# Semaphore thresholds and load order across the attention, weight-conversion and shared-expert phases, with a helper that isolates some waits

A Trainium2 kernel in raw Bass, reviewed for correctness before it was run.

## The reference

~~~python
import numpy as np
import jax
import jax.numpy as jnp
def _softmax(x, axis=-1):
    return jax.nn.softmax(x, axis=axis)
def _gelu(x):
    return jax.nn.gelu(x, approximate=True)
def _silu(x):
    return jax.nn.silu(x)
def _sigmoid(x):
    return jax.nn.sigmoid(x)
def _layernorm(x, axis=-1, eps=1e-05):
    m = jnp.mean(x, axis=axis, keepdims=True)
    v = jnp.var(x, axis=axis, keepdims=True)
    return (x - m) / jnp.sqrt(v + eps)
def _scatter_add(tgt, idx, src, axis=0):
    return tgt.at[idx].add(src)
def _segment_sum(src, seg, n):
    return jax.ops.segment_sum(src, seg, n)
kernel_name = 'mk_flamingo_gated_d1_seqx_r4_e49694'
def setup_inputs(seed: int=0):
    np.random.seed(seed)
    _w = jnp.asarray
    def _rec_inputs():
        import jax
        import jax.numpy as jnp
        _rk = jax.random.key(seed)
        x = -0.0002928 + 1 * jax.random.normal(jax.random.fold_in(_rk, 1), (16, 128, 256), jnp.float32)
        _lenS = 128 - jax.random.randint(jax.random.fold_in(_rk, 7), (16,), 0, max(1, 128 // 4) + 1, jnp.int32)
        _lenS2 = 128 - jax.random.randint(jax.random.fold_in(_rk, 8), (16,), 0, max(1, 128 // 4) + 1, jnp.int32)
        _ctx_1024P = jax.random.normal(jax.random.fold_in(_rk, 11), (16, 16, 256), jnp.float32)
        _ctx_1024c = jax.random.dirichlet(jax.random.fold_in(_rk, 511), 0.3 * jnp.ones((16,), jnp.float32), (16, 128))
        _ctx_1024t = jnp.einsum('bsk,bkd->bsd', _ctx_1024c, _ctx_1024P)
        _ctx_1024t = _ctx_1024t * jax.lax.rsqrt(jnp.mean(jnp.square(_ctx_1024t)) + 1e-12) * 0.953939
        ctx_1024 = -1.39393e-06 + 0.999914 * (_ctx_1024t + 0.3 * jax.random.normal(jax.random.fold_in(_rk, 611), (16, 128, 256), jnp.float32))
        fside_BxS2_0 = jax.random.uniform(jax.random.fold_in(_rk, 12), (16, 128), jnp.float32, 0.0, 0.999833)
        _g = jax.random.normal(jax.random.fold_in(_rk, 9001), (2, 1), jnp.float32)
        _g = jnp.sign(_g) * jnp.maximum(jnp.abs(_g), 1.0) + (_g == 0) * 1.0
        g_xattn = _g[0]
        g_ffn = _g[1]
        return (x, ctx_1024, fside_BxS2_0, g_xattn, g_ffn)
    x, ctx_1024, fside_BxS2_0, g_xattn, g_ffn = _rec_inputs()
    def _L0_xattn_setup():
        import jax, jax.numpy as jnp
        import numpy as np
        D_MODEL = 256
        NHEAD = 16
        HEAD_DIM = D_MODEL // NHEAD
        CLAMP_MIN = -0.2
        CLAMP_MAX = 0.2
        key = jax.random.key(seed)
        ks = jax.random.split(key, 16)
        B, T = (2, 512)
        s = 1.0 / np.sqrt(D_MODEL)
        inp = {'query': jax.random.normal(ks[0], (B, T, D_MODEL), jnp.float32), 'key': jax.random.normal(ks[1], (B, T, D_MODEL), jnp.float32), 'value': jax.random.normal(ks[2], (B, T, D_MODEL), jnp.float32), 'frac': jax.random.uniform(ks[3], (B, T), jnp.float32), 'Wq': jax.random.normal(ks[4], (D_MODEL, D_MODEL), jnp.float32) * s, 'bq': jnp.zeros((D_MODEL,), jnp.float32), 'Wk': jax.random.normal(ks[5], (D_MODEL, D_MODEL), jnp.float32) * s, 'bk': jnp.zeros((D_MODEL,), jnp.float32), 'Wv': jax.random.normal(ks[6], (D_MODEL, D_MODEL), jnp.float32) * s, 'bv': jnp.zeros((D_MODEL,), jnp.float32), 'Wo': jax.random.normal(ks[7], (D_MODEL, D_MODEL), jnp.float32) * s, 'bo': jnp.zeros((D_MODEL,), jnp.float32), 'alpha_pos': jax.random.normal(ks[8], (NHEAD,), jnp.float32) * 0.1, 'alpha_neg': jax.random.normal(ks[9], (NHEAD,), jnp.float32) * 0.1, 'gamma': jnp.float32(1.0), 'delta': jnp.float32(1.0)}
        return inp
    _L0_xattn_all = _L0_xattn_setup()
    _L0_xattn_in = {k: v for k, v in _L0_xattn_all.items() if k in ('Wq', 'bq', 'Wk', 'bk', 'Wv', 'bv', 'Wo', 'bo', 'alpha_pos', 'alpha_neg', 'gamma', 'delta')}
    del _L0_xattn_all
    def _L0_ffn_setup():
        import jax, jax.numpy as jnp
        import numpy as np
        B, S, DIM = (4, 512, 256)
        E, K, HID = (8, 2, 1024)
        key = jax.random.key(seed)
        ks = jax.random.split(key, 8)
        init = lambda k, sh: jax.random.normal(k, sh, jnp.float32) * 0.02
        return {'x': jax.random.normal(ks[0], (B, S, DIM), jnp.float32), 'gate_w': init(ks[1], (DIM, E)), 'gate_b': jnp.zeros((E,), jnp.float32), 'w1': init(ks[2], (E, DIM, HID)), 'b1': jnp.zeros((E, HID), jnp.float32), 'w2': init(ks[3], (E, HID, DIM)), 'b2': jnp.zeros((E, DIM), jnp.float32), 'ws1': init(ks[4], (DIM, HID)), 'bs1': jnp.zeros((HID,), jnp.float32), 'ws2': init(ks[5], (HID, DIM)), 'bs2': jnp.zeros((DIM,), jnp.float32)}
    _L0_ffn_all = _L0_ffn_setup()
    _L0_ffn_in = {k: v for k, v in _L0_ffn_all.items() if k in ('gate_w', 'gate_b', 'w1', 'b1', 'w2', 'b2', 'ws1', 'bs1', 'ws2', 'bs2')}
    del _L0_ffn_all
    return {'x': x, 'ctx_1024': ctx_1024, 'fside_BxS2_0': fside_BxS2_0, 'g_xattn': g_xattn, 'g_ffn': g_ffn, 'L0_xattn_Wq': _L0_xattn_in['Wq'], 'L0_xattn_bq': _L0_xattn_in['bq'], 'L0_xattn_Wk': _L0_xattn_in['Wk'], 'L0_xattn_bk': _L0_xattn_in['bk'], 'L0_xattn_Wv': _L0_xattn_in['Wv'], 'L0_xattn_bv': _L0_xattn_in['bv'], 'L0_xattn_Wo': _L0_xattn_in['Wo'], 'L0_xattn_bo': _L0_xattn_in['bo'], 'L0_xattn_alpha_pos': _L0_xattn_in['alpha_pos'], 'L0_xattn_alpha_neg': _L0_xattn_in['alpha_neg'], 'L0_xattn_gamma': _L0_xattn_in['gamma'], 'L0_xattn_delta': _L0_xattn_in['delta'], 'L0_ffn_gate_w': _L0_ffn_in['gate_w'], 'L0_ffn_gate_b': _L0_ffn_in['gate_b'], 'L0_ffn_w1': _L0_ffn_in['w1'], 'L0_ffn_b1': _L0_ffn_in['b1'], 'L0_ffn_w2': _L0_ffn_in['w2'], 'L0_ffn_b2': _L0_ffn_in['b2'], 'L0_ffn_ws1': _L0_ffn_in['ws1'], 'L0_ffn_bs1': _L0_ffn_in['bs1'], 'L0_ffn_ws2': _L0_ffn_in['ws2'], 'L0_ffn_bs2': _L0_ffn_in['bs2']}
def reference(x, ctx_1024, fside_BxS2_0, g_xattn, g_ffn, L0_xattn_Wq, L0_xattn_bq, L0_xattn_Wk, L0_xattn_bk, L0_xattn_Wv, L0_xattn_bv, L0_xattn_Wo, L0_xattn_bo, L0_xattn_alpha_pos, L0_xattn_alpha_neg, L0_xattn_gamma, L0_xattn_delta, L0_ffn_gate_w, L0_ffn_gate_b, L0_ffn_w1, L0_ffn_b1, L0_ffn_w2, L0_ffn_b2, L0_ffn_ws1, L0_ffn_bs1, L0_ffn_ws2, L0_ffn_bs2):
    import jax
    import jax.numpy as jnp
    def _L0_xattn_ref(query, key, value, frac, Wq, bq, Wk, bk, Wv, bv, Wo, bo, alpha_pos, alpha_neg, gamma, delta):
        import jax, jax.numpy as jnp
        import numpy as np
        D_MODEL = 256
        NHEAD = 16
        HEAD_DIM = D_MODEL // NHEAD
        CLAMP_MIN = -0.2
        CLAMP_MAX = 0.2
        B, T, _ = query.shape
        scale = HEAD_DIM ** (-0.5)
        def proj(x, W, b):
            y = x @ W.T + b
            return y.reshape(B, T, NHEAD, HEAD_DIM).transpose(0, 2, 1, 3)
        Q = proj(query, Wq, bq)
        K = proj(key, Wk, bk)
        V = proj(value, Wv, bv)
        logits = jnp.einsum('bhqd,bhkd->bhqk', Q, K) * scale
        D = jnp.clip(frac[:, None, :] - frac[:, :, None], CLAMP_MIN, CLAMP_MAX)
        D_pos = jnp.maximum(D, 0.0)
        D_neg = jnp.minimum(D, 0.0)
        ap = alpha_pos[None, :, None, None]
        an = alpha_neg[None, :, None, None]
        stoich_bias = ap * D_pos[:, None] + an * D_neg[:, None]
        attn = gamma * logits + delta * stoich_bias
        probs = jax.nn.softmax(attn, axis=-1)
        out = jnp.einsum('bhqk,bhkd->bhqd', probs, V)
        out = out.transpose(0, 2, 1, 3).reshape(B, T, D_MODEL)
        return out @ Wo.T + bo
    def _L0_ffn_ref(x, gate_w, gate_b, w1, b1, w2, b2, ws1, bs1, ws2, bs2):
        import jax, jax.numpy as jnp
        import numpy as np
        B, S, DIM = (4, 512, 256)
        E, K, HID = (8, 2, 1024)
        orig_shape = x.shape
        xf = x.reshape(-1, DIM)
        logits = xf @ gate_w + gate_b
        top_w, top_i = jax.lax.top_k(logits, K)
        gw = jax.nn.softmax(top_w, axis=-1).astype(xf.dtype)
        combine = (gw[:, :, None] * jax.nn.one_hot(top_i, E, dtype=xf.dtype)).sum(axis=1)
        out = jnp.zeros_like(xf)
        for e in range(E):
            h = jax.nn.gelu(xf @ w1[e] + b1[e], approximate=False)
            out = out + combine[:, e:e + 1] * (h @ w2[e] + b2[e])
        shared = jax.nn.gelu(xf @ ws1 + bs1, approximate=False) @ ws2 + bs2
        return (out + shared).reshape(orig_shape)
    x = x + jnp.tanh(g_xattn[0]) * _L0_xattn_ref(_layernorm(x, axis=-1), ctx_1024, ctx_1024, fside_BxS2_0, L0_xattn_Wq, L0_xattn_bq, L0_xattn_Wk, L0_xattn_bk, L0_xattn_Wv, L0_xattn_bv, L0_xattn_Wo, L0_xattn_bo, L0_xattn_alpha_pos, L0_xattn_alpha_neg, L0_xattn_gamma, L0_xattn_delta)
    x = x + jnp.tanh(g_ffn[0]) * _L0_ffn_ref(_layernorm(x, axis=-1), L0_ffn_gate_w, L0_ffn_gate_b, L0_ffn_w1, L0_ffn_b1, L0_ffn_w2, L0_ffn_b2, L0_ffn_ws1, L0_ffn_bs1, L0_ffn_ws2, L0_ffn_bs2)
    return x
_drawn_inputs = setup_inputs
def setup_inputs(seed=0):
    import zlib
    import numpy as np
    out = dict(_drawn_inputs(seed))
    spreads = {'L0_xattn_bq': (0.0, 0.373),
     'L0_xattn_bk': (0.0, 2.0),
     'L0_xattn_bv': (0.0, 0.1),
     'L0_xattn_bo': (0.0, 0.1),
     'L0_ffn_gate_b': (0.0, 0.1),
     'L0_ffn_b1': (0.0, 0.357),
     'L0_ffn_b2': (0.0, 0.1),
     'L0_ffn_bs1': (0.0, 0.281),
     'L0_ffn_bs2': (0.0, 0.1)}
    factors = {'fside_BxS2_0': 36.744, 'L0_xattn_alpha_pos': 45.449, 'L0_xattn_alpha_neg': 42.115}
    for name, (base, spread) in spreads.items():
        noise = np.random.default_rng([zlib.crc32(name.encode()), seed]).standard_normal(out[name].shape)
        drawn = base * np.exp(spread * noise) if base else spread * noise
        out[name] = jnp.asarray(drawn.astype(out[name].dtype))
    for name, factor in factors.items():
        out[name] = (out[name] * factor).astype(out[name].dtype)
    return out
~~~

## The kernel before

This version deadlocked:

~~~text
DeadlockException: Deadlock detected!
simulate(): machine quiescent with 25 timeline(s) still parked — deadlock:
  core 0 I-1545: parked on SemWait { wait: SyncWait { sync_type: semaphore, id: 135, ant_name: Some("pt_hi"), wait_mode: sem_ge_imm, wait_value: Some(5), wait_reg: None }, receive_overhead_ns: 11 }
  core 0 I-2992: parked on DeviceAcquire { device: Engine { engine: PE, component: WAIT_STAGE }, role: OTHER, parts: DeviceParts { mask: 65535, mode: 0 } }
  core 0 I-2992: parked on SemWait { wait: SyncWait { sync_type: semaphore, id: 140, ant_name: Some("oT_ready"), wait_mode: sem_ge_imm, wait_value: Some(1), wait_reg: None }, receive_overhead_ns: 29 }
  core 0 I-2993: parked on DeviceAcquire { device: Engine { engine: PE, component: WAIT_STAGE }, role: OTHER, parts: DeviceParts { mask: 65535, mode: 0 } }
  core 0 I-2995: parked on DeviceAcquire { device: Engine { engine: PE, component: WAIT_STAGE }, role: OTHER, parts: DeviceParts { mask: 65535, mode: 0 } }
  core 0 I-2996: parked on DeviceAcquire { device: Engine { engine: PE, component: WAIT_STAGE }, role: OTHER, parts: DeviceParts { mask: 65535, mode: 0 } }
  core 0 I-2997: parked on DeviceAcquire { device: Engine { engine: PE, component: WAIT_STAGE }, role: OTHER, parts: DeviceParts { mask: 65535, mode: 0 } }
  core 0 I-2998: parked on DeviceAcquire { device: Engine { engine: PE, component: WAIT_STAGE }, role: OTHER, parts: DeviceParts { mask: 65535, mode: 0 } }
[cut]
~~~

Parts that the change does not touch are left out, as marked.

~~~python
import concourse.bass as bass
from concourse import mybir
from contextlib import ExitStack
P = 128
B, T, D = 16, 128, 256
H, HD = 16, 16
E, HID = 8, 1024
N = B * T
DC = D // P
HC = HID // P
R = 4
HR = H // R
STEPS = B * R
PAIRS = B // 2
TOPK = 2
SLOTS = N * TOPK // P + E - 1
GROUPS = N // 512
CLAMP = 0.2
EPS = 1e-5
ROW = D + 2
WS = 2 * 2 * DC * HID
W1H, W1L, W2H, W2L = (k * DC * HID for k in range(4))
EARLY = 6
C_ID, C_UP = 0, P
C_EVEN, C_ODD, C_R0, C_R1, C_R01 = (2 * P + k for k in range(5))
C_IOTA = 2 * P + 5
C_TOK = C_IOTA + E
C_PAD = C_TOK + B
C_TILE = C_PAD + 1
C_N = C_TILE + SLOTS
K_BQ, K_BK, K_BV, K_FR = 0, DC, 2 * DC, 3 * DC
K_BS1 = K_FR + B
K_B1 = K_BS1 + HC
K_GW = K_B1 + E * HC
K_N = K_GW + DC * E
V_AP, V_AN, V_GAMMA, V_DELTA, V_GX, V_GF = 0, H, 2 * H, 2 * H + 1, 2 * H + 2, 2 * H + 3
V_GB = 2 * H + 4
V_BO = V_GB + E
V_BS2 = V_BO + D
V_N = V_BS2 + D
def head(r, j):
    return 8 * (j // 2) + 2 * r + j % 2
def build(nc, x, ctxT, frac, wproj, consts, cols, rows, b2, w1, w2, xs_dram, out):
    fp32, bf16 = mybir.dt.float32, mybir.dt.bfloat16
    i32, u32 = mybir.dt.int32, mybir.dt.uint32
    ALU, ACT, AX = mybir.AluOpType, mybir.ActivationFunctionType, mybir.AxisListType
    with ExitStack() as ctx:
        def sb(name, shape, dt=fp32):
            return ctx.enter_context(nc.sbuf_tensor(name, shape, dt))
        def sem(name):
            return ctx.enter_context(nc.semaphore(name))
        W = sb("W", [P, (1 + E) * WS], bf16)
# ... lines 53 to 142 left out
        bank = [ctx.enter_context(nc.psum_tensor(f"bank{k}", [P, 512], fp32)) for k in range(8)]
# ... lines 144 to 163 left out
        wd_ready, we_ready, sel_ready, rank_ps, routed = (sem("wd_ready"), sem("we_ready"), sem("sel_ready"),
                                                        sem("rank_ps"), sem("routed"))
        pay_ready = sem("pay_ready")
        dispatched = [sem(f"dispatched{k}") for k in range(2)]
        su_ps, sg_ready, sh_ready, sd_used, sy_ps, acc_ready = (sem("su_ps"), sem("sg_ready"), sem("sh_ready"),
                                                              sem("sd_used"), sem("sy_ps"), sem("acc_ready"))
        out_written = sem("out_written")
        xs_in = [sem(f"xs_in{k}") for k in range(2)]
        xsT_ps, xs_hi, xs_lo, ids_ready = sem("xsT_ps"), sem("xs_hi"), sem("xs_lo"), sem("ids_ready")
        b1_ready, up_ps, g_ready, h_ready, down_ps, y_ready = (sem("b1_ready"), sem("up_ps"), sem("g_ready"),
                                                               sem("h_ready"), sem("down_ps"), sem("y_ready"))
        added = [sem(f"added{k}") for k in range(2)]
        dpos_done, dneg_done, conv_hi = sem("dpos_done"), sem("dneg_done"), sem("conv_hi")
        vh_done, rs_done, st_done, sh_hi, h_hi, acc_half = (sem("vh_done"), sem("rs_done"), sem("st_done"),
                                                          sem("sh_hi"), sem("h_hi"), sem("acc_half"))
        def pairs(eng, body):
            body(0, 0)
            body(1, 1)
            with eng.Fori(1, PAIRS - 1) as i:
                body(2 * i, 0)
                body(2 * i + 1, 1)
            body(B - 2, 0)
            body(B - 1, 1)
        def tiles(eng, body):
            body(0, 0, True)
            body(1, 1, True)
            with eng.Fori(1, SLOTS // 2) as i:
                body(2 * i, 0, True)
                body(2 * i + 1, 1, True)
            body(SLOTS - 1, 0, False)
        def first(b, n=1):
            return isinstance(b, int) and b < n
        def last(b):
            return isinstance(b, int) and b == B - 1
        block = ctx.enter_context(nc.Block())
        @block.sync
        def _(sp):
            sp.dma_start(cst[:], consts).then_inc(ld_par, 16)
            sp.dma_start(col[:], cols).then_inc(ld_par, 16)
            sp.dma_start(row[:], rows.to_broadcast([P, V_N])).then_inc(ld_par, 16)
            for k in range(4):
                sp.dma_start(xres[:, k * 4 * D:(k + 1) * 4 * D].rearrange("p (b d) -> p b d", d=D),
                             x[4 * k:4 * k + 4].rearrange("b p d -> p b d")).then_inc(ld_x[k], 16)
            sp.dma_start(wp.rearrange("p (k d) -> p k d", d=D), wproj.rearrange("k (c p) d -> p (k c) d", p=P)).then_inc(ld_wp, 16)
            def load_seq(b, par):
                if not first(b, 2):
                    sp.wait_ge(v_ps, b - 1)
                    sp.wait_ge(d_ready, b - 1)
                sp.dma_start(cT[par].rearrange("p (c t) -> p c t", c=DC),
                             ctxT[:, :, bass.ds(b * T, T)].rearrange("c p t -> p c t")).then_inc(ld_ctx[par], 16)
                sp.dma_start(fr[par], frac[:, bass.ds(b * T, T)].to_broadcast([P, T])).then_inc(ld_ctx[par], 16)
            load_seq(0, 0)
            load_seq(1, 1)
            sp.dma_start(stage[:], b2.to_broadcast([P, E * D])).then_inc(ld_b2, 16)
            sp.wait_ge(pad_ready, 1)
            sp.dma_start(xs_dram.rearrange("(j p) d -> p j d", p=P),
                         padt.rearrange("p (o d) -> p o d", o=1).to_broadcast([P, SLOTS, ROW])).then_inc(pad_written, 16)
            sp.dma_start(out[N:N + P, :], padt[:, 0:D]).then_inc(pad_written, 16)
            def load_weights(s, half):
                for k in range(2):
                    if not (isinstance(s, int) and s == 0 and half == 0):
                        sp.wait_ge(converted, 4 * s + 2 * half + k - 1)
                    if half == 0:
                        sp.dma_start(stage[:, k * HID:(k + 1) * HID],
                                     w1[bass.ds(s * D + k * P, P), :]).then_inc(ld_st[k], 16)
                    else:
                        sp.dma_start(stage[:, k * HID:(k + 1) * HID].rearrange("p (c d) -> p c d", d=D),
                                     w2[bass.ds(s * HID + k * 4 * P, 4 * P), :]
                                     .rearrange("(c p) d -> p c d", p=P)).then_inc(ld_st[k], 16)
            sp.wait_ge(b2_done, 1)
            load_weights(0, 0)
            load_weights(0, 1)
            with sp.Fori(1, PAIRS) as i:
                load_seq(2 * i, 0)
                load_seq(2 * i + 1, 1)
                load_weights(i, 0)
                load_weights(i, 1)
            load_weights(PAIRS, 0)
            load_weights(PAIRS, 1)
            with sp.Fori(0, GROUPS) as g:
                sp.wait_ge(acc_ready, 4 * g + 4)
                sp.dma_start(out[bass.ds(g * 512, 512), :].rearrange("(t p) d -> p t d", p=P),
                             xres[:, bass.ds(g * 4 * D, 4 * D)].rearrange("p (t d) -> p t d", d=D)).then_inc(out_written, 16)
            for k in range(2):
                sp.wait_ge(dispatched[k], 16 * TOPK * B // 2)
            sp.wait_ge(converted, 4 * (1 + E))
            def load_tile(j, par):
                if not first(j, 2):
                    sp.wait_ge(xsT_ps, j - 1)
                    sp.wait_ge(ids_ready, j - 1)
                sp.dma_start(xs[par], xs_dram[bass.ds(j * P, P), :]).then_inc(xs_in[par], 16)
            load_tile(0, 0)
            load_tile(1, 1)
            with sp.Fori(1, SLOTS // 2) as i:
                load_tile(2 * i, 0)
                load_tile(2 * i + 1, 1)
            load_tile(SLOTS - 1, 0)
        @block.gpsimd
        def _(pool):
# ... lines 263 to 270 left out
            pool.wait_ge(pool_own, own[0])
            pool.wait_ge(ld_par, 48)
            nc.gpsimd.tensor_copy(padt[:, D + 1:D + 2], cst[:, C_PAD:C_PAD + 1]).then_inc(pad_ready, 1)
            pool.wait_ge(setup_act, 2)
# ... lines 275 to 278 left out
            nc.gpsimd.tensor_tensor(rstd1[:], rstd1[:], mhalf[:], ALU.pow).then_inc(ln1_rstd, 1)
            pool.wait_ge(setup_dve, 1)
            def seq(b, par):
                i = b // 2 if isinstance(b, int) else None
                if isinstance(b, int):
                    pool.wait_ge(ld_ctx[par], 32 * (i + 1))
                else:
                    pool.wait_ge(ld_ctx[par], 16 * (b - par) + 32)
                if not first(b):
                    pool.wait_ge(pb_ready, R * b)
                nc.gpsimd.tensor_tensor(dd, fr[par], col[:, bass.ds(K_FR + b, 1)].to_broadcast([P, T]), ALU.subtract).then_inc(d_ready, 1)
                pool.wait_ge(d_ready, b + 1)
                pool.wait_ge(ld_par, 48)
                nc.gpsimd.tensor_scalar(dpos, dd, 0.0, CLAMP, ALU.max, ALU.min).then_inc(dpos_done, 1)
                if not first(b, 2):
                    pool.wait_ge(biased, R * (b - 1))
                    pool.wait_ge(ld_par, 48)
                nc.gpsimd.tensor_scalar(dneg[par], dd, 0.0, -CLAMP, ALU.min, ALU.max).then_inc(dneg_done, 1)
                pool.wait_ge(dpos_done, b + 1)
                pool.wait_ge(setup_dve, 1)
                for r in range(R):
                    if not first(b):
                        pool.wait_ge(scored, R * b + r - 3)
                    pool.wait_ge(setup_dve, 1)
                    for j in range(HR):
                        h = head(r, j)
                        ins = nc.gpsimd.tensor_scalar(pb[r][:, j * T:(j + 1) * T], dpos, apd[:, h:h + 1], None, ALU.mult)
                    ins.then_inc(pb_ready, 1)
                pool.wait_ge(xh_ready, b + 1)
                xb = xres[:, bass.ds(b * D, D)]
                nc.gpsimd.tensor_tensor(xb, xb, bo_t, ALU.add).then_inc(xb_ready, 1)
            def convert(s, half):
                for k in range(2):
                    base = s * WS + (W2H if half else W1H) + k * HID
                    hi = W[:, bass.ds(base, HID)]
                    lo = W[:, bass.ds(base + DC * HID, HID)]
# ... lines 315 to 323 left out
            for par in range(2):
                both(par, par, 0)
            with pool.Fori(1, EARLY) as i:
                for par in range(2):
                    both(2 * i + par, par, i)
            with pool.Fori(EARLY, PAIRS) as i:
                for par in range(2):
                    both(2 * i + par, par)
# ... lines 332 to 335 left out
            nc.gpsimd.tensor_tensor(rstd2[:], rstd2[:], mhalf[:], ALU.pow).then_inc(ln2_rstd, 1)
            pool.wait_ge(x1_ready, B)
            with pool.Fori(EARLY, 1 + E) as s:
                convert(s, 0)
                convert(s, 1)
            pool.wait_ge(pad_written, 32)
            with pool.Fori(0, PAIRS) as i:
                for par in range(2):
                    b = 2 * i + par
                    pool.wait_ge(pay_ready, b + 1)
                    pool.wait_ge(pad_written, 32)
                    for k in range(TOPK):
                        nc.gpsimd.indirect_dma_start(
                            xs_dram, bass.IndirectOffsetOnAxis(place[:, par, k:k + 1], axis=0),
                            pay[:, par, k, :], None).then_inc(dispatched[par], 16)
            pool.wait_ge(out_written, 16 * GROUPS)
            def add_tile(j, par):
                pool.wait_ge(y_ready, j + 1)
                pool.wait_ge(ids_ready, j + 1)
                if not first(j):
                    pool.wait_ge(added[1 - par], 16 * ((j + 1) // 2) if isinstance(j, int) else 8 * (j + par))
                pool.wait_ge(out_written, 16 * GROUPS)
                nc.gpsimd.indirect_dma_start(
                    out, bass.IndirectOffsetOnAxis(idu[:, par, :], axis=0),
                    ysb[par], None, compute_op=ALU.add).then_inc(added[par], 16)
            add_tile(0, 0)
            add_tile(1, 1)
            with pool.Fori(1, SLOTS // 2) as i:
                add_tile(2 * i, 0)
                add_tile(2 * i + 1, 1)
            add_tile(SLOTS - 1, 0)
            pool.wait_ge(added[0], 16 * (SLOTS // 2 + 1))
            pool.wait_ge(added[1], 16 * (SLOTS // 2))
        @block.scalar
        def _(act):
            act.wait_ge(ld_par, 48)
            nc.scalar.activation(tgx[:], row[:, V_GX:V_GX + 1], ACT.Tanh).then_inc(setup_act, 1)
            nc.scalar.activation(tgf[:], row[:, V_GF:V_GF + 1], ACT.Tanh).then_inc(setup_act, 1)
            act.wait_ge(setup_dve, 1)
            def move_xhT(b):
                act.wait_ge(xhT_ps, b + 1)
                if not first(b):
                    act.wait_ge(v_ps, b)
                nc.scalar.activation(xhT, psM[:, 0:DC * T], ACT.Copy).then_inc(xhT_ready, 1)
            def move_q(b, par):
                act.wait_ge(qk_ps, b + 1)
                if not first(b, 2):
                    act.wait_ge(s_ps, R * (b - 1))
                for c in range(DC):
                    nc.scalar.activation(qT[par][:, c * T:(c + 1) * T], psQK[:, c * T:(c + 1) * T], ACT.Identity,
# ... lines 386 to 394 left out
            def high(n, k, wait_free):
                act.wait_ge(pt_ps, n + 1)
                if wait_free:
                    act.wait_ge(pv, n - 1)
                nc.scalar.activation(pth[k], psT[k][:], ACT.Copy).then_inc(pt_hi, 1)
            def exps(n, r, par):
                act.wait_ge(scored, n + 1)
                for j in range(HR):
                    q = r * HR + j
# ... lines 404 to 406 left out
            def move_oT(b):
                act.wait_ge(oT_ps, b + 1)
                if not first(b):
                    act.wait_ge(y_ps, b)
                for c in range(DC):
                    ins = nc.scalar.activation(oT[:, c * T:(c + 1) * T], psM[:, c * T:(c + 1) * T], ACT.Identity,
                                               bias=col[:, K_BV + c:K_BV + c + 1])
                ins.then_inc(oT_ready, 1)
            def seq(b, par):
                for r in range(R):
                    n = R * b + r
                    if not (first(b) and r == 0):
                        high(n - 1, (r - 1) % 2, not (first(b) and r < 3))
                    if r == 3 and not first(b):
                        move_oT(b - 1)
                    if r == 0 and not first(b, 2):
                        act.wait_ge(o_ready, b - 1)
                    exps(n, r, par)
                    if not last(b):
# ... lines 426 to 433 left out
            move_k(0, 0)
            pairs(act, seq)
            high(STEPS - 1, 1, True)
            move_oT(B - 1)
            def high2(b, par):
                act.wait_ge(x2T_ps, b + 1)
                nc.scalar.activation(xT2[:, 0:DC * N].rearrange("p (c n) -> p c n", c=DC)[:, :, bass.ds(b * T, T)],
                                     bank[6 + par][:, 0:DC * T].rearrange("p (c t) -> p c t", c=DC), ACT.Copy).then_inc(x2_hi, 1)
            with act.Fori(0, PAIRS) as i:
                high2(2 * i, 0)
                high2(2 * i + 1, 1)
            act.wait_ge(wd_ready, 1)
            nc.scalar.activation(ed[:], ed[:], ACT.Exp).then_inc(we_ready, 1)
            with act.Fori(0, GROUPS) as g:
                for c in range(HC):
                    act.wait_ge(su_ps, HC * g + c + 1)
                    if True:
                        act.wait_ge(sh_ready, HC * g + c + 1)
                    nc.scalar.activation(hbuf[:, c % 2, :], bank[c % 2][:], ACT.Gelu,
                                         bias=col[:, K_BS1 + c:K_BS1 + c + 1]).then_inc(sg_ready, 1)
            def high_tile(j, par):
                act.wait_ge(xsT_ps, j + 1)
                if not first(j, 2):
                    act.wait_ge(up_ps, 2 * (j - 1))
                nc.scalar.activation(xsT[par][:, 0:DC * P], bank[6 + par][:, 0:DC * P], ACT.Copy).then_inc(xs_hi, 1)
            def gelu_tile(j, par):
                act.wait_ge(b1_ready, j + 1)
                for half in range(2):
                    act.wait_ge(up_ps, 2 * j + half + 1)
                    if not first(j):
                        act.wait_ge(h_ready, 2 * (j - 1) + half + 1)
                    for c in range(4):
                        ins = nc.scalar.activation(hbuf[:, half, c * P:(c + 1) * P],
# ... lines 467 to 469 left out
            high_tile(0, 0)
            tiles(act, lambda j, par, more: (more and high_tile(j + 1, 1 - par), gelu_tile(j, par)))
        @block.vector
        def _(dve):
            own = [0]
            def link(ins):
                own[0] += 1
                ins.then_inc(dve_own, 1)
                dve.wait_ge(dve_own, own[0])
            dve.wait_ge(ld_par, 48)
            link(nc.vector.tensor_scalar(gs[:], row[:, V_GAMMA:V_GAMMA + 1], -(HD ** -0.5), None, ALU.mult))
            link(nc.vector.tensor_scalar(bqs[:], col[:, K_BQ:K_BQ + DC], gs[:, 0:1], None, ALU.mult))
# ... lines 482 to 489 left out
            link(nc.vector.memset(oneb[:], 1.0))
            nc.vector.tensor_copy(selb[:], cst[:, C_R01:C_R01 + 1].to_broadcast([P, P])).then_inc(setup_dve, 1)
            for b in range(B):
                if b % 4 == 0:
# ... lines 494 to 510 left out
            def bias(n, r, par, b):
# ... lines 512 to 516 left out
                for j in range(HR):
                    h = head(r, j)
                    ins = nc.vector.scalar_tensor_tensor(sc[r][:, j * T:(j + 1) * T], dneg[par], and_[:, h:h + 1],
                                                         psS[r % 2][:, j * T:(j + 1) * T], ALU.mult, ALU.add)
                ins.then_inc(biased, 1)
            def low(n, k, wait_free):
                dve.wait_ge(pt_hi, n + 1)
                if wait_free:
                    dve.wait_ge(pv, n - 1)
                nc.vector.tensor_tensor(ptl[k], psT[k][:], pth[k], ALU.subtract).then_inc(pt_lo, 1)
            def least(n, r, par, b):
                dve.wait_ge(pb_ready, n + 1)
                dve.wait_ge(biased, n + 1)
                if not first(b, 2):
                    dve.wait_ge(probs, n - 7)
                dve.wait_ge(setup_dve, 1)
                for j in range(HR):
                    s = sc[r][:, j * T:(j + 1) * T]
                    q = r * HR + j
                    ins = nc.vector.tensor_tensor_reduce(out=s, in0=s, in1=pb[r][:, j * T:(j + 1) * T], scale=1.0,
                                                         scalar=3.0e38, op0=ALU.add, op1=ALU.min, accum_out=mn[:, par, q:q + 1])
                ins.then_inc(scored, 1)
            def output(b, par):
                dve.wait_ge(pv, R * b + R)
                if not first(b):
# ... lines 542 to 547 left out
                        psO[:, c * P:(c + 1) * P].rearrange("p (r e d) -> p r e d", r=R, e=2),
                        rs[:].rearrange("p (r c e o) -> p c r e o", r=R, c=DC, o=1)[:, c].to_broadcast([P, R, 2, HD]),
                        ALU.mult)
                ins.then_inc(o_ready, 1)
            def residual(b):
                dve.wait_ge(y_ps, b + 1)
                dve.wait_ge(xb_ready, b + 1)
                xb = xres[:, bass.ds(b * D, D)]
                nc.vector.scalar_tensor_tensor(xb, psVY[:, D:2 * D], tgx[:, 0:1], xb, ALU.mult, ALU.add).then_inc(x1_ready, 1)
                dve.wait_ge(x1_ready, b + 1)
                dve.wait_ge(setup_dve, 1)
                nc.vector.bn_stats(st6[:, bass.ds(b, 1), :].rearrange("p b k -> p (b k)"), xb).then_inc(st_done, 1)
            def seq(b, par):
                if not last(b):
                    norm1(b + 1)
                for r in range(R):
                    n = R * b + r
                    bias(n, r, par, b)
                    if r == 1 and not first(b):
                        output(b - 1, 1 - par)
                    if r == 2 and not last(b):
                        values(b + 1, 1 - par)
                    if not (first(b) and r == 0):
                        low(n - 1, (r - 1) % 2, not (first(b) and r < 3))
                    least(n, r, par, b)
                    if r == 3 and not first(b):
                        residual(b - 1)
            norm1(0)
# ... lines 576 to 581 left out
            pairs(dve, seq)
            low(STEPS - 1, 1, True)
            output(B - 1, 1)
            residual(B - 1)
# ... lines 586 to 589 left out
            def norm2(b, par):
                dve.wait_ge(x2T_ps, b - 1) if not first(b, 2) else None
                nc.vector.tensor_scalar(hbuf[:, par, 0:D], xres[:, bass.ds(b * D, D)], mv2[:, bass.ds(b, 1), 0],
                                        rstd2[:, bass.ds(b, 1)], ALU.subtract, ALU.mult).then_inc(xh2_ready, 1)
# ... lines 594 to 662 left out
            dve.wait_ge(routed, 1)
            dve.wait_ge(pad_written, 32)
            def payload(b, par, k, m):
                if k == 0:
                    nc.vector.tensor_copy(place[:, par, :], posu[:, :, bass.ds(b, 1)].rearrange("p k b -> p (k b)"))
                nc.vector.tensor_scalar(pay[:, par, k, 0:D], xres[:, bass.ds(b * D, D)], mv2[:, bass.ds(b, 1), 0],
                                        rstd2[:, bass.ds(b, 1)], ALU.subtract, ALU.mult)
                ins = nc.vector.tensor_copy(pay[:, par, k, D:ROW], wid[:, bass.ds(b, 1), k, :].rearrange("p b k -> p (b k)"))
                if k == 1:
                    ins.then_inc(pay_ready, 1)
            def shared_group(g, y):
                for c in range(HC):
                    m = HC * g + c
                    dve.wait_ge(sg_ready, m + 1)
                    dve.wait_ge(sd_used, m + 1)
                    nc.vector.tensor_copy(hsplit[:, c % 2, 0, :], hbuf[:, c % 2, :]).then_inc(sh_hi, 1)
                    dve.wait_ge(sh_hi, m + 1)
                    nc.vector.tensor_tensor(hsplit[:, c % 2, 1, :], hbuf[:, c % 2, :], hsplit[:, c % 2, 0, :],
                                            ALU.subtract).then_inc(sh_ready, 1)
                    b, k = 4 * g + c // 2, c % 2
                    par = (c // 2) % 2
                    if k == 0 and not (first(g) and c < 4):
                        dve.wait_ge(dispatched[par], 16 * (4 * g + c // 2 - par))
                    payload(b, par, k, m)
                dve.wait_ge(sy_ps, g + 1)
                for t in range(4):
                    xb = xres[:, bass.ds((4 * g + t) * D, D)]
                    nc.vector.scalar_tensor_tensor(xb, bank[2 + 2 * y + t // 2][:, (t % 2) * D:(t % 2 + 1) * D], tgf[:, 0:1], xb,
                                                   ALU.mult, ALU.add).then_inc(acc_half, 1)
                dve.wait_ge(acc_half, 4 * g + 4)
                dve.wait_ge(setup_pool, 1)
                for t in range(4):
                    xb = xres[:, bass.ds((4 * g + t) * D, D)]
                    nc.vector.tensor_tensor(xb, xb, bs2t, ALU.add).then_inc(acc_ready, 1)
            nc.vector.sem_inc(sh_ready, 2)
            shared_group(0, 0)
            shared_group(1, 1)
            with dve.Fori(1, GROUPS // 2) as i:
                shared_group(2 * i, 0)
                shared_group(2 * i + 1, 1)
            def low_tile(j, par):
                e = dve.value_load(tei[0:1, bass.ds(j, 1)], min_val=0, max_val=E - 1)
                if not first(j, 2):
                    dve.wait_ge(g_ready, 2 * (j - 1))
                    dve.wait_ge(added[par], 16 * ((j - 1 + 1) // 2) if isinstance(j, int) else 8 * (j - par))
                nc.vector.tensor_copy(b1t[:, par, :], col[:, bass.ds(K_B1 + e * HC, HC)]).then_inc(b1_ready, 1)
                dve.wait_ge(xs_in[par], 16 * (j // 2) + 16 if isinstance(j, int) else 8 * (j - par) + 16)
                nc.vector.tensor_copy(wx[:, par, :], xs[par][:, D:D + 1])
                nc.vector.tensor_copy(idu[:, par, :], xs[par][:, D + 1:D + 2]).then_inc(ids_ready, 1)
# ... lines 712 to 716 left out
            def split_tile(j, par):
                for half in range(2):
                    dve.wait_ge(g_ready, 2 * j + half + 1)
                    if half == 0 and not first(j, 2):
                        dve.wait_ge(down_ps, j - 1)
                    hi = hs[par][:, half * 512:(half + 1) * 512]
# ... lines 723 to 726 left out
            def weigh(j, par):
                dve.wait_ge(down_ps, j + 1)
                if not first(j, 2):
                    dve.wait_ge(added[par], 16 * (j // 2) if isinstance(j, int) else 8 * (j - par))
                nc.vector.tensor_scalar(ysb[par], bank[4 + par][:, 0:D], wx[:, par, 0:1], None, ALU.mult).then_inc(y_ready, 1)
            low_tile(0, 0)
# ... lines 733 to 737 left out
                split_tile(j, par)
            tiles(dve, body)
            weigh(SLOTS - 1, (SLOTS - 1) % 2)
        @block.tensor
        def _(pe):
            def mm(o, a, b, start, stop, **kw):
                return nc.tensor.matmul(o, a, b, start=start, stop=stop, **kw)
            def turn_xh(b):
                pe.wait_ge(xh_ready, b + 1)
                if not first(b, 2):
                    pe.wait_ge(oT_ready, b - 1)
                for c in range(DC):
                    ins = nc.tensor.transpose(psM[:, c * T:(c + 1) * T], xh[:, c * P:(c + 1) * P], ident)
                ins.then_inc(xhT_ps, 1)
            def project(b, par):
                pe.wait_ge(xhT_ready, b + 1)
                pe.wait_ge(ld_ctx[par], 32 * (b // 2 + 1) if isinstance(b, int) else 16 * (b - par) + 32)
                if not first(b):
                    pe.wait_ge(qk_ready, b)
                for k, src in ((0, xhT), (1, cT[par])):
                    for o in range(DC):
                        for c in range(DC):
                            ins = mm(psQK[:, (k * DC + o) * T:(k * DC + o + 1) * T], wproj_at(k, c)[:, o * P:(o + 1) * P],
                                     src[:, c * T:(c + 1) * T], c == 0, c == DC - 1)
                ins.then_inc(qk_ps, 1)
                if not first(b, 2):
                    pe.wait_ge(x1_ready, b - 1)
                if not first(b):
                    pe.wait_ge(v_ready, b)
                for c in range(DC):
                    ins = mm(psVY[:, 0:D], cT[par][:, c * T:(c + 1) * T], wproj_at(2, c), c == 0, c == DC - 1)
                ins.then_inc(v_ps, 1)
            def scores(n, r, par, b):
                if r == 0:
                    pe.wait_ge(qk_ready, b + 1)
                if not (first(b) and r < 2):
                    pe.wait_ge(biased, n - 1)
                rows = slice(32 * r, 32 * r + 32)
                for j in range(HR):
                    c, e = j // 2, j % 2
                    ins = mm(psS[r % 2][:, j * T:(j + 1) * T], qT[par][rows, c * T:(c + 1) * T],
                             kz[par][rows, (e * DC + c) * T:(e * DC + c + 1) * T], True, True)
                ins.then_inc(s_ps, 1)
            def turn_probs(n, r, b):
                pe.wait_ge(probs, n + 1)
                if not (first(b) and r < 2):
                    pe.wait_ge(pt_lo, n - 1)
                for j in range(HR):
# ... lines 786 to 802 left out
            def turn_o(b):
                pe.wait_ge(o_ready, b + 1)
                if not last(b):
                    pe.wait_ge(xhT_ready, b + 3) if not (isinstance(b, int) and b + 3 > B) else None
                for c in range(DC):
                    ins = nc.tensor.transpose(psM[:, c * T:(c + 1) * T], on[:, c * P:(c + 1) * P], ident)
                ins.then_inc(oT_ps, 1)
            def project_o(b):
                pe.wait_ge(oT_ready, b + 1)
                if not (isinstance(b, int) and b + 3 > B):
                    pe.wait_ge(v_ready, b + 3)
# ... lines 814 to 816 left out
            def seq(b, par):
                for r in range(R):
# ... lines 819 to 834 left out
                    if r == 2 and not first(b):
                        turn_o(b - 1)
            pe.wait_ge(ld_par, 48)
            turn_xh(0)
            pe.wait_ge(ld_wp, 16)
# ... lines 840 to 845 left out
            def turn2(b, par):
# ... lines 847 to 851 left out
                ins.then_inc(x2T_ps, 1)
            pe.wait_ge(x1_ready, B)
            turn2(0, 0)
            turn2(1, 1)
            with pe.Fori(1, PAIRS) as i:
                turn2(2 * i, 0)
                turn2(2 * i + 1, 1)
            pe.wait_ge(x2_lo, B)
            for b in range(B):
                for c in range(DC):
                    for p in range(4):
                        xk = xT2[:, (p % 2) * DC * N + c * N + b * T:(p % 2) * DC * N + c * N + (b + 1) * T]
                        ins = mm(bank[4][:, b * E:(b + 1) * E], xk, gwhl[:, p // 2, c, :],
                                 c == 0 and p == 0, c == DC - 1 and p == 3)
            ins.then_inc(gate_ps, 1)
            pe.wait_ge(sel_ready, 1)
            sel = selm.rearrange("p b e -> p (b e)")
            mm(bank[5][:, 0:B * E], upb[:], sel, True, True)
            mm(bank[5][:, B * E:2 * B * E], oneb[:], sel, True, True).then_inc(rank_ps, 1)
            def w_up(base, part, c, j):
                return W[:, bass.ds(base + (W1L if part else W1H) + c * HID + j * P, P)]
            def w_down(base, part, j):
                return W[:, bass.ds(base + (W2L if part else W2H) + j * D, D)]
            def shared_up(g, j):
                pe.wait_ge(sg_ready, HC * g + j + 1)
                n = 0
                for wpart, xpart in ((0, 0), (1, 0), (0, 1)):
                    for c in range(DC):
                        ins = mm(bank[j % 2][:], w_up(0, wpart, c, j),
                                 xT2[:, bass.ds(xpart * DC * N + c * N + g * 512, 512)], n == 0, n == 5)
                        n += 1
                ins.then_inc(su_ps, 1)
            def shared_down(g, y, j):
                pe.wait_ge(sh_ready, HC * g + j + 3)
                if j == 0 and not first(g, 2):
                    pe.wait_ge(acc_half, 4 * (g - 1))
                n = 0
                for hpart, wpart in ((0, 0), (0, 1), (1, 0)):
                    for t in range(4):
                        ins = mm(bank[2 + 2 * y + t // 2][:, (t % 2) * D:(t % 2 + 1) * D],
                                 hsplit[:, j % 2, hpart, t * P:(t + 1) * P], w_down(0, wpart, j),
                                 j == 0 and n == 0 and t % 2 == 0, j == HC - 1 and n == 2, skip_group_check=True)
                    n += 1
                ins.then_inc(sd_used, 1)
                return ins
            pe.wait_ge(routed, 1)
            pe.wait_ge(converted, 4)
            def shared_group(g, y):
                shared_up(g, 0)
                for j in range(1, HC):
                    shared_up(g, j)
                    shared_down(g, y, j - 1)
                shared_down(g, y, HC - 1)
                nc.tensor.matmul(bank[7][:, 0:1], oneb[:], oneb[:, 0:1], start=True, stop=True).then_inc(sy_ps, 1)
            pe.sem_inc(sd_used, 2)
            shared_group(0, 0)
            shared_group(1, 1)
            with pe.Fori(1, GROUPS // 2) as i:
                shared_group(2 * i, 0)
                shared_group(2 * i + 1, 1)
            def turn_tile(j, par):
                pe.wait_ge(xs_in[par], 16 * (j // 2) + 16 if isinstance(j, int) else 8 * (j - par) + 16)
                if not first(j, 2):
                    pe.wait_ge(xs_lo, j - 1)
# ... lines 916 to 959 left out
def kernel(**inputs):
# ... lines 961 to 973 left out
    consts = np.concatenate([
        np.eye(P), p[:, None] < p[None, :],
        np.stack([p % 32 < HD, p % 32 >= HD, p == 0, p == 1, p < 2], 1),
        np.tile(np.arange(E), (P, 1)), p[:, None] + T * np.arange(B)[None], N + p[:, None],
        np.tile(np.arange(SLOTS), (P, 1))], axis=1).astype(f)
# ... lines 979 to 992 left out
    for name, v in dict(x=x, ctxT=ctxT, frac=frac, wproj=wproj, consts=consts, cols=cols, rows=rows,
                        b2=b2, w1=w1, w2=w2).items():
        arrays[name] = np.ascontiguousarray(v)
        args.append(nc.dram_tensor(name, v.shape, mybir.dt.from_np(v.dtype), kind="ExternalInput").ap())
    xs_dram = nc.dram_tensor("xs_dram", (SLOTS * P, ROW), mybir.dt.float32).ap()
    out = nc.dram_tensor("out", (N + P, D), mybir.dt.float32, kind="ExternalOutput").ap()
# ... lines 999 to 1002 left out
~~~

## The change

The change makes the cross-engine reuse waits in `turn_xh`, `project` and the shared expert name the last earlier use of the buffer or PSUM bank that is about to be reused. `turn_xh` and the V part of `project` step back one sequence, and the shared expert's gelu/split/down pipeline runs on unprimed counts with explicit first-trip exceptions. The sync engine loads weight sets only as far as the pool engine converts them during attention, and loads the rest after the last context. `wait_alone` gives chosen waits an instruction of their own, by following them with an increment of a semaphore that nobody reads, in place of a second wait that is always met.

~~~diff
--- before.py
+++ after.py
@@ -183,8 +183,14 @@
                 body(2 * i, 0)
                 body(2 * i + 1, 1)
             body(B - 2, 0)
             body(B - 1, 1)
+        passed = {}
+        def wait_alone(eng, name, s, value):
+            if name not in passed:
+                passed[name] = sem(f"passed_{name}")
+            eng.wait_ge(s, value)
+            eng.sem_inc(passed[name], 1)
         def tiles(eng, body):
             body(0, 0, True)
             body(1, 1, True)
             with eng.Fori(1, SLOTS // 2) as i:
@@ -232,15 +238,19 @@
                                      .rearrange("(c p) d -> p c d", p=P)).then_inc(ld_st[k], 16)
             sp.wait_ge(b2_done, 1)
             load_weights(0, 0)
             load_weights(0, 1)
-            with sp.Fori(1, PAIRS) as i:
+            with sp.Fori(1, EARLY) as i:
                 load_seq(2 * i, 0)
                 load_seq(2 * i + 1, 1)
                 load_weights(i, 0)
                 load_weights(i, 1)
-            load_weights(PAIRS, 0)
-            load_weights(PAIRS, 1)
+            with sp.Fori(EARLY, PAIRS) as i:
+                load_seq(2 * i, 0)
+                load_seq(2 * i + 1, 1)
+            with sp.Fori(EARLY, 1 + E) as s:
+                load_weights(s, 0)
+                load_weights(s, 1)
             with sp.Fori(0, GROUPS) as g:
                 sp.wait_ge(acc_ready, 4 * g + 4)
                 sp.dma_start(out[bass.ds(g * 512, 512), :].rearrange("(t p) d -> p t d", p=P),
                              xres[:, bass.ds(g * 4 * D, 4 * D)].rearrange("p (t d) -> p t d", d=D)).then_inc(out_written, 16)
@@ -286,21 +296,17 @@
                     pool.wait_ge(ld_ctx[par], 16 * (b - par) + 32)
                 if not first(b):
                     pool.wait_ge(pb_ready, R * b)
                 nc.gpsimd.tensor_tensor(dd, fr[par], col[:, bass.ds(K_FR + b, 1)].to_broadcast([P, T]), ALU.subtract).then_inc(d_ready, 1)
-                pool.wait_ge(d_ready, b + 1)
-                pool.wait_ge(ld_par, 48)
+                wait_alone(pool, "pool", d_ready, b + 1)
                 nc.gpsimd.tensor_scalar(dpos, dd, 0.0, CLAMP, ALU.max, ALU.min).then_inc(dpos_done, 1)
                 if not first(b, 2):
-                    pool.wait_ge(biased, R * (b - 1))
-                    pool.wait_ge(ld_par, 48)
+                    wait_alone(pool, "pool", biased, R * (b - 1))
                 nc.gpsimd.tensor_scalar(dneg[par], dd, 0.0, -CLAMP, ALU.min, ALU.max).then_inc(dneg_done, 1)
-                pool.wait_ge(dpos_done, b + 1)
-                pool.wait_ge(setup_dve, 1)
+                wait_alone(pool, "pool", dpos_done, b + 1)
                 for r in range(R):
                     if not first(b):
-                        pool.wait_ge(scored, R * b + r - 3)
-                    pool.wait_ge(setup_dve, 1)
+                        wait_alone(pool, "pool", scored, R * b + r - 3)
                     for j in range(HR):
                         h = head(r, j)
                         ins = nc.gpsimd.tensor_scalar(pb[r][:, j * T:(j + 1) * T], dpos, apd[:, h:h + 1], None, ALU.mult)
                     ins.then_inc(pb_ready, 1)
@@ -341,10 +347,9 @@
             pool.wait_ge(pad_written, 32)
             with pool.Fori(0, PAIRS) as i:
                 for par in range(2):
                     b = 2 * i + par
-                    pool.wait_ge(pay_ready, b + 1)
-                    pool.wait_ge(pad_written, 32)
+                    wait_alone(pool, "pool", pay_ready, b + 1)
                     for k in range(TOPK):
                         nc.gpsimd.indirect_dma_start(
                             xs_dram, bass.IndirectOffsetOnAxis(place[:, par, k:k + 1], axis=0),
                             pay[:, par, k, :], None).then_inc(dispatched[par], 16)
@@ -352,10 +357,9 @@
             def add_tile(j, par):
                 pool.wait_ge(y_ready, j + 1)
                 pool.wait_ge(ids_ready, j + 1)
                 if not first(j):
-                    pool.wait_ge(added[1 - par], 16 * ((j + 1) // 2) if isinstance(j, int) else 8 * (j + par))
-                pool.wait_ge(out_written, 16 * GROUPS)
+                    wait_alone(pool, "pool", added[1 - par], 16 * ((j + 1) // 2) if isinstance(j, int) else 8 * (j + par))
                 nc.gpsimd.indirect_dma_start(
                     out, bass.IndirectOffsetOnAxis(idu[:, par, :], axis=0),
                     ysb[par], None, compute_op=ALU.add).then_inc(added[par], 16)
             add_tile(0, 0)
@@ -443,15 +447,18 @@
                 high2(2 * i, 0)
                 high2(2 * i + 1, 1)
             act.wait_ge(wd_ready, 1)
             nc.scalar.activation(ed[:], ed[:], ACT.Exp).then_inc(we_ready, 1)
-            with act.Fori(0, GROUPS) as g:
+            def gelu_shared(g):
                 for c in range(HC):
                     act.wait_ge(su_ps, HC * g + c + 1)
-                    if True:
-                        act.wait_ge(sh_ready, HC * g + c + 1)
+                    if not (first(g) and c < 2):
+                        act.wait_ge(sh_ready, HC * g + c - 1)
                     nc.scalar.activation(hbuf[:, c % 2, :], bank[c % 2][:], ACT.Gelu,
                                          bias=col[:, K_BS1 + c:K_BS1 + c + 1]).then_inc(sg_ready, 1)
+            gelu_shared(0)
+            with act.Fori(1, GROUPS) as g:
+                gelu_shared(g)
             def high_tile(j, par):
                 act.wait_ge(xsT_ps, j + 1)
                 if not first(j, 2):
                     act.wait_ge(up_ps, 2 * (j - 1))
@@ -525,12 +532,11 @@
                     dve.wait_ge(pv, n - 1)
                 nc.vector.tensor_tensor(ptl[k], psT[k][:], pth[k], ALU.subtract).then_inc(pt_lo, 1)
             def least(n, r, par, b):
                 dve.wait_ge(pb_ready, n + 1)
-                dve.wait_ge(biased, n + 1)
                 if not first(b, 2):
                     dve.wait_ge(probs, n - 7)
-                dve.wait_ge(setup_dve, 1)
+                wait_alone(dve, "dve", biased, n + 1)
                 for j in range(HR):
                     s = sc[r][:, j * T:(j + 1) * T]
                     q = r * HR + j
                     ins = nc.vector.tensor_tensor_reduce(out=s, in0=s, in1=pb[r][:, j * T:(j + 1) * T], scale=1.0,
@@ -553,10 +559,9 @@
                 dve.wait_ge(y_ps, b + 1)
                 dve.wait_ge(xb_ready, b + 1)
                 xb = xres[:, bass.ds(b * D, D)]
                 nc.vector.scalar_tensor_tensor(xb, psVY[:, D:2 * D], tgx[:, 0:1], xb, ALU.mult, ALU.add).then_inc(x1_ready, 1)
-                dve.wait_ge(x1_ready, b + 1)
-                dve.wait_ge(setup_dve, 1)
+                wait_alone(dve, "dve", x1_ready, b + 1)
                 nc.vector.bn_stats(st6[:, bass.ds(b, 1), :].rearrange("p b k -> p (b k)"), xb).then_inc(st_done, 1)
             def seq(b, par):
                 if not last(b):
                     norm1(b + 1)
@@ -673,9 +678,10 @@
             def shared_group(g, y):
                 for c in range(HC):
                     m = HC * g + c
                     dve.wait_ge(sg_ready, m + 1)
-                    dve.wait_ge(sd_used, m + 1)
+                    if not (first(g) and c < 2):
+                        dve.wait_ge(sd_used, m - 1)
                     nc.vector.tensor_copy(hsplit[:, c % 2, 0, :], hbuf[:, c % 2, :]).then_inc(sh_hi, 1)
                     dve.wait_ge(sh_hi, m + 1)
                     nc.vector.tensor_tensor(hsplit[:, c % 2, 1, :], hbuf[:, c % 2, :], hsplit[:, c % 2, 0, :],
                                             ALU.subtract).then_inc(sh_ready, 1)
@@ -693,9 +699,8 @@
                 dve.wait_ge(setup_pool, 1)
                 for t in range(4):
                     xb = xres[:, bass.ds((4 * g + t) * D, D)]
                     nc.vector.tensor_tensor(xb, xb, bs2t, ALU.add).then_inc(acc_ready, 1)
-            nc.vector.sem_inc(sh_ready, 2)
             shared_group(0, 0)
             shared_group(1, 1)
             with dve.Fori(1, GROUPS // 2) as i:
                 shared_group(2 * i, 0)
@@ -743,10 +748,10 @@
             def mm(o, a, b, start, stop, **kw):
                 return nc.tensor.matmul(o, a, b, start=start, stop=stop, **kw)
             def turn_xh(b):
                 pe.wait_ge(xh_ready, b + 1)
-                if not first(b, 2):
-                    pe.wait_ge(oT_ready, b - 1)
+                if not first(b, 3):
+                    pe.wait_ge(oT_ready, b - 2)
                 for c in range(DC):
                     ins = nc.tensor.transpose(psM[:, c * T:(c + 1) * T], xh[:, c * P:(c + 1) * P], ident)
                 ins.then_inc(xhT_ps, 1)
             def project(b, par):
@@ -759,10 +764,10 @@
                         for c in range(DC):
                             ins = mm(psQK[:, (k * DC + o) * T:(k * DC + o + 1) * T], wproj_at(k, c)[:, o * P:(o + 1) * P],
                                      src[:, c * T:(c + 1) * T], c == 0, c == DC - 1)
                 ins.then_inc(qk_ps, 1)
-                if not first(b, 2):
-                    pe.wait_ge(x1_ready, b - 1)
+                if not first(b, 3):
+                    pe.wait_ge(x1_ready, b - 2)
                 if not first(b):
                     pe.wait_ge(v_ready, b)
                 for c in range(DC):
                     ins = mm(psVY[:, 0:D], cT[par][:, c * T:(c + 1) * T], wproj_at(2, c), c == 0, c == DC - 1)
@@ -872,18 +877,19 @@
                 return W[:, bass.ds(base + (W1L if part else W1H) + c * HID + j * P, P)]
             def w_down(base, part, j):
                 return W[:, bass.ds(base + (W2L if part else W2H) + j * D, D)]
             def shared_up(g, j):
-                pe.wait_ge(sg_ready, HC * g + j + 1)
+                if not (first(g) and j < 2):
+                    pe.wait_ge(sg_ready, HC * g + j - 1)
                 n = 0
                 for wpart, xpart in ((0, 0), (1, 0), (0, 1)):
                     for c in range(DC):
                         ins = mm(bank[j % 2][:], w_up(0, wpart, c, j),
                                  xT2[:, bass.ds(xpart * DC * N + c * N + g * 512, 512)], n == 0, n == 5)
                         n += 1
                 ins.then_inc(su_ps, 1)
             def shared_down(g, y, j):
-                pe.wait_ge(sh_ready, HC * g + j + 3)
+                pe.wait_ge(sh_ready, HC * g + j + 1)
                 if j == 0 and not first(g, 2):
                     pe.wait_ge(acc_half, 4 * (g - 1))
                 n = 0
                 for hpart, wpart in ((0, 0), (0, 1), (1, 0)):
@@ -902,9 +908,8 @@
                     shared_up(g, j)
                     shared_down(g, y, j - 1)
                 shared_down(g, y, HC - 1)
                 nc.tensor.matmul(bank[7][:, 0:1], oneb[:], oneb[:, 0:1], start=True, stop=True).then_inc(sy_ps, 1)
-            pe.sem_inc(sd_used, 2)
             shared_group(0, 0)
             shared_group(1, 1)
             with pe.Fori(1, GROUPS // 2) as i:
                 shared_group(2 * i, 0)
~~~

## The check

The check is the build for the chip, then a run in the instruction-level simulator with its race detector on. The run must end, and the outputs must be finite and agree with the reference within bounds. The ways it can end:

A. it passes
B. a data race: two accesses to the same memory (SBUF, PSUM or DRAM) that nothing orders, a PSUM bank conflict among them
C. a semaphore race: a wait that different increments can meet, or an increment or clear that is not ordered with a wait and can change what the wait sees
D. deadlock or hang: instructions wait on each other for ever, whether the build finds the cycle, the simulator stops, or the run times out
E. NaN or inf turns up in an output or on the way
F. wrong values: finite, but they differ from the reference by more than the check allows
G. a read of memory that was never written or still holds another tile's data, or an access out of bounds
H. the build refuses the kernel: no space, an operand or instruction that the hardware rules do not allow, or a check of the builder such as low-precision accumulation
I. the chip stops the program with an error

## The review, before the run

**psM, shared by xh and o transposes.** `turn_o(b)` waits `xhT_ready, b + 3`, so `turn_xh(b+2)` must come before it in PE order. The last `turn_o` ahead of `turn_xh(b)` is therefore `turn_o(b-3)`, and its evacuation brings `oT_ready` to b-2. The new wait is exactly that. The old `b - 1` asked for a transpose that PE had not yet issued.
- `turn_xh(2)` has no `turn_o` before it, so `first(b, 3)` is right. The first looped call is b=3 and waits for 1.
- At the tail, `turn_o(14)` and `turn_o(15)` skip the `xhT_ready` wait. The preceding `project_o` has already waited `oT_ready` 14 and 15.

**psVY, V and Y halves of one bank.** `project_o(b)` waits `v_ready, b + 3`, so `project(b+2)` precedes it. V of b must outlive only `residual(b-3)`, which gives `x1_ready >= b-2`, as written. Each `project_o(b)` is in turn behind `residual(b-1)`, because `project(b+2)` waited `x1_ready >= b`. For b=14 and 15 the order comes from `output(b)` following `residual(b-1)` in DVE order, then `o_ready`, `oT_ps` and `oT_ready`. No bank overlap found.

**Stage and weights.** Load m = 4s+2·half+k waits `converted >= m-1`, the conversion of the previous user of stage half k.
- The pool converts sets 0 to 5 during attention, which gives 24 increments. The old loop reached m=26 (needs 25) in trip 6, ahead of `load_seq(14)`, which would hang.
- Now trips 1 to 5 load sets 1 to 5, trips 6 and 7 load contexts only, and sets 6 to 8 follow. The total is 36, matching `4 * (1 + E)`.
- `load_weights(i,1)` needs up to 4i+2, which is `convert(i,0)`. Its context was loaded earlier in the same trip, so there is no cycle.

**Shared expert**, with m = 8g+c:
- `bank[j%2]`: `sg_ready >= m-1` means gelu m-2 has read it.
- `hbuf`: `sh_ready >= m-1` means DVE split m-2.
- `hsplit`: `sd_used >= m-1` means PE consumed m-2.
- `shared_down` needs `sh_ready >= m+1`.

Both `sem_inc(..., 2)` primings are gone along with the offsets that relied on them. PE order up0, up1, down0, up2 closes without a cycle. Across groups, up(8) waits for 7. The exceptions apply only to static group 0, because ACT now peels it. Banks 2 to 5 are still protected by `acc_half`.

**Payload and dispatch.** Each sequence adds 32 to `dispatched[par]`, and the wait is 16·(b-par). Payload reads `xres` before the group-end update, in DVE order. The pool finishes late conversions before dispatch, and SP supplies them before its output stores, so the DVE wait can be met.

**`wait_alone`.** No one waits on `passed_pool` or `passed_dve`, one engine increments each, and the counts stay below 200. In the pool's first sequence the per-r `setup_dve` wait is gone, but the pool waits on it before `seq`. The removed `ld_par` waits were also met earlier. `add_tile(0)` keeps the global `out_written` wait ahead of it. The `added` arithmetic is unchanged: 16i for even tiles and 16(i+1) for odd ones. The semaphores are created lazily after `nc.Block()` was entered and released before it exits, which looks harmless.

**PSUM flags.** The shared-down start flag falls only on the even half of each bank. By the Trainium skill's "PSUM — Partial Sum Buffer", that clears the whole bank's bits, so the odd half's first write overwrites. Shapes and dtypes are untouched.

**Least trusted place.** The exact interleave in the PE `seq` body and in the DVE tile `body` is not shown. A residual deadlock could come from `project_o(b-1)` placed after the next sequence's first attend, or from `low_tile(j+1)` ahead of `weigh(j-1)`. The visible waits are consistent with the safe placements. Router near-ties are a smaller numerical risk.

Chances: A 60%, B 10%, C 4%, D 14%, E 1%, F 6%, G 2%, H 2%, I 1%.

Forecast: A

## The result

The version passed the check.

## Why

**What the earlier run decides.** The version before stopped with a PE instruction parked on `oT_ready`, value 1, and another wait on `pt_hi`, value 5.

Two visible PE waits can ask for `oT_ready` 1: the old `turn_xh(2)` (`b - 1`) and `project_o(0)`. In code order `turn_o(0)` stands in `seq(1)` at `r == 2`. The call of `turn_xh(2)` is in lines left out, but the cycle closes wherever it stands:
- `turn_o(0)` waits `xhT_ready, b + 3`, that is 3, so `turn_xh(2)` must come first.
- The old `turn_xh(2)` waited `oT_ready` 1, which `move_oT(0)` gives only after `turn_o(0)`.

The `pt_hi` value fits `low(4)` on the vector engine, a follower of the stalled PE.

**psM now.** `first(b, 3)` frees `turn_xh(2)`. `turn_xh(3)` waits for 1, given by `move_oT(0)`, whose printed waits need nothing from sequence 3. A threshold of b-3 would not by itself cover the read of psM by `move_oT(b-3)`; `project_o(b-3)` standing ahead on PE would. That order is not shown. Not run.

**psVY now.** The old `project(2)` asked for `x1_ready` 1. That comes from `residual(0)`, behind `project_o(0)`, which waits `v_ready, b + 3`, hence `values(2)` and `project(2)` itself. This second cycle follows from the printed waits if, as the names say, `values` gives `v_ready` and `project_o` gives `y_ps`; those increments are in lines left out, and the old run does not single the cycle out. The new `b - 2` breaks it.

**Weight loads.** The old trip 6 reached `load_weights(6, 1)`, whose first wait is `converted` 25. The pool's early trips cover sets 0 to 5, at four conversions each 24. `load_seq(14)` stood one trip later on SP. On the pool, `convert(6, 0)` stood after every sequence. So SP would have waited for the pool and the pool for SP. Not run: the old version stopped sooner. Now the largest wait in the mixed loop is 22, all contexts are issued next, and sets 6 to 8 end at 34 of 36.

**Shared expert.** With m = 8g+c, four reuses hold at distance two: `bank[j % 2]` by `sg_ready` m-1, `hbuf` by `sh_ready` m-1, `hsplit` by `sd_used` m-1, and the accumulation banks by `acc_half` 4(g-1). `shared_down` asks for its own split, `HC * g + j + 1`.

Thresholds and primings had to change together; these slips are not run:
- `j + 3` without `nc.vector.sem_inc(sh_ready, 2)` deadlocks. PE order is up(j+1), down(j), up(j+2), and split j+2 needs up(j+2).
- The priming kept with `j + 1` lets `shared_down(0)` read `hsplit` before DVE writes it.
- The old `sg_ready, HC * g + j + 1` made the first `shared_up` wait for the gelu of its own result. No priming of `sg_ready` is visible.

ACT needed `gelu_shared(0)` peeled because `first(g)` is true only for a Python integer.

**wait_alone.** Each removed companion wait was met earlier: `ld_par` and `setup_dve` before the pool's `seq`, `pad_written` and `out_written` before their loops, and DVE's `setup_dve` through `pb_ready` and `xb_ready`, which the pool gives only after its own `setup_dve` wait. Nobody waits on `passed_pool` or `passed_dve`. With SLOTS = 39 the pool's count ends at 106 + 16 + 38 = 160 and DVE's at 64 + 16 = 80.

**Not settled.** No run leaves out one part of the change, so the pass does not show which edits were necessary, nor whether `wait_alone` was needed in place of the paired waits. The PE `seq` interleave and the DVE tile `body` are covered only by the pass itself.

## On a chip

No chip run is shown, so time and the real overlap of engines stay open. The Trainium skill's "DMA: Bandwidth & Descriptors" says that an accumulating DMA can lose a write to the same bytes that lands while it is in flight, and that additions are lost if a destination index repeats within one DMA. The code answers the first with the `out_written` wait before `add_tile(0)` and the `added[1 - par]` wait; that indices are unique within a tile rests partly on routing lines left out.

## The review in hindsight

The forecast was right. The step that decided it was deriving each threshold from the PE program order that other waits force: "`turn_o(b)` waits `xhT_ready, b + 3`, so `turn_xh(b+2)` must come before it in PE order." That makes b-2 both sufficient and reachable, and explains why b-1 was not.

The stage count (24 conversions against a wait of 25 ahead of `load_seq(14)`) and the paired removal of primings and offsets were also worked out with numbers.

One sentence is badly put: "V of b must outlive only `residual(b-3)`". It is the write of V for b that has to come after `residual(b-3)` has read the bank; the conclusion drawn is still correct.

The review also left evidence unused. It did not tie the printed `oT_ready` wait of 1 to the old `turn_xh(2)`, nor mention that the old first `shared_up` waited for its own gelu with no visible priming. Its 14% for a deadlock rested on call orders in lines left out.

## What to carry to other kernels

When a wait guards a reused buffer, find the last use that the engines' orders put before the reuse, check that the wait covers every access of that use on every engine, and check that it asks for nothing that is issued later; the old `turn_xh` waited for one use later and deadlocked. When priming increments are removed, recompute every threshold on that semaphore on all engines, and check that first-trip exceptions fall on statically unrolled trips. Where a loader and a consumer feed each other, compare the largest wait in each loop with the increments available before the consumer needs the loader again.
